# A change to a kernel

A Trainium2 kernel in raw Bass for eight cores. Each change is traced through the code before it is run; then its result is given, and at the end why.

## The inputs

The reference program's inputs, by name, type and shape, before any split over the cores:

~~~text
dense_ctx: float32 [2048, 16]
ids: int32 [2048, 32]
tbl_0: float32 [12500, 256]
tbl_1: float32 [1000, 256]
tbl_2: float32 [1250, 256]
tbl_3: float32 [12500, 256]
tbl_4: float32 [1250, 256]
tbl_5: float32 [1250, 256]
tbl_6: float32 [1000, 256]
tbl_7: float32 [12500, 256]
tbl_8: float32 [12500, 256]
tbl_9: float32 [1250, 256]
tbl_10: float32 [1250, 256]
tbl_11: float32 [1250, 256]
tbl_12: float32 [1250, 256]
tbl_13: float32 [1250, 256]
tbl_14: float32 [1250, 256]
tbl_15: float32 [1250, 256]
tbl_16: float32 [1250, 256]
tbl_17: float32 [12500, 256]
tbl_18: float32 [1000, 256]
tbl_19: float32 [1250, 256]
tbl_20: float32 [12500, 256]
tbl_21: float32 [12500, 256]
tbl_22: float32 [1250, 256]
tbl_23: float32 [1000, 256]
tbl_24: float32 [1000, 256]
tbl_25: float32 [1000, 256]
tbl_26: float32 [1250, 256]
tbl_27: float32 [1250, 256]
tbl_28: float32 [1000, 256]
tbl_29: float32 [1250, 256]
tbl_30: float32 [1250, 256]
tbl_31: float32 [1000, 256]
W_top1: float32 [512, 512]
b_top1: float32 [512]
W_top2: float32 [512, 256]
b_top2: float32 [256]
W_top3: float32 [256, 1]
~~~

## The kernel

This version passes the check below. Parts that the changes do not touch are left out, as marked.

~~~python
from contextlib import ExitStack
import concourse.bass as bass
from concourse import mybir
P = 128
F32 = mybir.dt.float32
F32R = mybir.dt.float32r
I32 = mybir.dt.int32
U32 = mybir.dt.uint32
ALU = mybir.AluOpType
ACT = mybir.ActivationFunctionType
CORES = 8
N_FEAT = 32
DEPTH = 256
HALVES = DEPTH // P
N_DENSE = 16
TILES = 2
ROWS = TILES * P
LOOKED = (1, 6, 18, 23, 24, 25)
N_LOOK = len(LOOKED)
GATHERED = tuple(f for f in range(N_FEAT) if f not in LOOKED)
F = len(GATHERED)
SLOTS = GATHERED + LOOKED
ROW_TILES = 8
CHUNKS = 2 * N_LOOK
CHUNK_TILES = ROW_TILES // 2
GATHERS = ROWS * F // P
UNITS = GATHERS // 2
UNIT = 2 * P
LAST_UNIT = UNITS - 1
SPLIT_FROM = 1
SPLIT_CHUNK = 2 * SPLIT_FROM
PART_RING = 3
assert UNITS * UNIT == ROWS * F
X_RING = 28
PACE = 320
PACE_LAST, LAST_GATHERS = 80, 4
ONEHOT_RING = 4
STAGE_RING = 8
QUAD = P // N_FEAT
Q = P // QUAD
QUADS = TILES * Q
GROUP = 4
TILE_GROUPS = Q // GROUP
K_TILES = 4
B = 8
BLOCKS = ((8, 0), (16, 0), (24, 0), (24, 16))
SQUARES = (8, 24)
EARLY_BLOCKS, LATE_BLOCKS = (1, 2), (0, 3)
T_COLUMNS = (slice(16, 24), slice(24, 32), slice(0, 16))
T_PIECES = len(T_COLUMNS)
WARM_FIRST, WARM_IDS, WARM_LAST = 16, 8, 8
FIRST_CHUNKS = 3
LOOK_AT = {0: tuple(range(FIRST_CHUNKS)), **{step: (FIRST_CHUNKS + step - 1,) for step in range(1, CHUNKS - FIRST_CHUNKS + 1)}}
DOTS_FROM = CHUNKS - FIRST_CHUNKS
ONEHOTS_AHEAD = 2
QUADS_A_STEP = 5
def copied_at(step):
    if step < DOTS_FROM:
        return (step - 1,) if step > 0 else ()
    return (step - 1, step) if step == DOTS_FROM else (step,)
def quads_until(step):
    if step < DOTS_FROM:
        return 0
    whole = UNIT * min(step, UNITS) // F // QUAD
    return whole if step >= UNITS else min(whole, QUADS_A_STEP * (step - DOTS_FROM + 1))
HALF_QUADS = (UNIT * LAST_UNIT + P) // F // QUAD
assert QUADS - GROUP < HALF_QUADS < QUADS
GROUP_STARTS = (*range(0, QUADS, GROUP), HALF_QUADS, QUADS)
GROUPS = len(GROUP_STARTS) - 1
GROUPS_UNTIL_TILE = (TILE_GROUPS, GROUPS)
PAIR = 2 * N_FEAT
PAIRED_FROM = 13
def group_of(q):
    g = max(g for g in range(GROUPS) if GROUP_STARTS[g] <= q)
    return g, q - GROUP_STARTS[g], GROUP_STARTS[g + 1] - GROUP_STARTS[g]
def groups_until(step):
    return sum(end <= quads_until(step) for end in GROUP_STARTS[1:])
FIRST_DONE = next(step for step in range(UNITS) if quads_until(step) >= Q)
STAGES = (None, None, "turn", "layer1a", "layer1b", "layer2", "layer3")
FIRST_TILE_AT = {FIRST_DONE + k: what for k, what in enumerate(STAGES)}
LAYER1_PARTS = {"layer1a": (0, 1), "layer1b": (2, 3)}
def by_dve(u):
    if u <= DOTS_FROM:
        return u % 2 == 0
    if FIRST_DONE < u <= FIRST_DONE + 2:
        return False
    return u % 2 == 0 and u != LAST_UNIT
def copied_by_dve(u):
    return sum(by_dve(v) or v == LAST_UNIT for v in range(u))
def copied_by_act(u):
    return sum(not by_dve(v) for v in range(u))
def unit_spans(u, at=0, end=UNIT):
    spans = []
    while at < end:
        row, slot = divmod(UNIT * u + at, F)
        left = end - at
        if slot or left < F:
            piece = (at, row, 1, slot, min(F - slot, left))
        else:
            piece = (at, row, left // F, 0, F)
        spans.append(piece)
        at += piece[2] * piece[4]
    return spans
def row_places():
    return [(q // Q, Q * j + q % Q) for q in range(QUADS) for j in range(QUAD)]
def operand_rows():
    def row(a, b):
        i, m = sorted((SLOTS[a], SLOTS[b]))
        return i * (2 * N_FEAT - i - 1) // 2 + (m - i - 1)
    n_pairs = N_FEAT * (N_FEAT - 1) // 2
    rows = []
# ... lines 112 to 122 left out
def build(nc, ids, ids_looked, joined, tables, dense, w1, b1, w2, b2, w3, y):
    H1, H2 = w1.shape[2], w2.shape[2]
    M1, M2 = H1 // P, H2 // P
    TABLE_P = tables[0].shape[0]
    TABLE_SPLIT = TABLE_P // 16 * 16
    with ExitStack() as ctx:
        def sb(name, shape, dt=F32):
            return ctx.enter_context(nc.sbuf_tensor(name, shape, dt))
        def ps(name, shape):
            return ctx.enter_context(nc.psum_tensor(name, shape, F32))
        def sem(name):
            return ctx.enter_context(nc.semaphore(name))
        ids_sb = sb("ids_sb", [P, 2, GATHERS], I32)
        rows_sb = sb("rows_sb", [P, GATHERS], U32)
        X = sb("X", [P, X_RING, DEPTH])
        pace = sb("pace", [P, PACE])
        XT = sb("XT", [P, HALVES, ROWS, N_FEAT])
        ids_row = XT[0:1, 0, 0:N_LOOK * ROWS // N_FEAT, :].bitcast(I32).rearrange("p b f -> p (b f)").rearrange("p (n r) -> p n r", n=N_LOOK)
        ids_f32 = sb("ids_f32", [1, N_LOOK, ROWS], F32R)
        ones = sb("ones", [1, P], F32R)
        ones_f32 = sb("ones_f32", [1, P])
        row_of = sb("row_of", [P, ROW_TILES])
        stage = [sb(f"stage{k}", [P, CHUNK_TILES, DEPTH]) for k in range(STAGE_RING)]
        def chunk_of(q):
            return stage[q % STAGE_RING][0:TABLE_P, :, :]
        onehot = [sb(f"onehot{k}", [P, CHUNK_TILES, ROWS], F32R) for k in range(ONEHOT_RING)]
        part_hi = [sb(f"part_hi{k}", [P, CHUNK_TILES, DEPTH], F32R) for k in range(PART_RING)]
        part_lo = [sb(f"part_lo{k}", [P, CHUNK_TILES, DEPTH], F32R) for k in range(PART_RING)]
        Z = sb("Z", [P, N_FEAT, Q])
        T = sb("T", [P, 2, N_FEAT, N_FEAT // 2])
        TT = sb("TT", [P, K_TILES, P])
        h1 = sb("h1", [P, M1, P])
        h2 = sb("h2", [P, M2, P])
        y_sb = sb("y_sb", [1, TILES, P])
# ... lines 157 to 162 left out
        ident = sb("ident", [P, P])
        below = sb("below", [P, B, B])
        xt_ps = [ps(f"xt_ps{k}", [P, HALVES, UNIT]) for k in range(2)]
        dots_ps = [ps(f"dots_ps{k}", [P, GROUP, P]) for k in range(2)]
        def turned_rows(u, h):
            return xt_ps[u % 2][:, h, :]
        def last_rows(e, h):
            if e == 0:
                return xt_ps[LAST_UNIT % 2][:, h, 0:P]
            return (xt_ps[1 - LAST_UNIT % 2][:, 0, 0:P], banks[0][:, 0, :])[h]
        banks = [ps(f"bank{k}", [P, 4, P]) for k in range(4)]
        look_ps = [[banks[h][:, 2 * k:2 * k + 2, :].rearrange("p a b -> p (a b)") for h in range(HALVES)] for k in range(2)]
        PAIR_TILES = CHUNK_TILES // 2
# ... lines 176 to 179 left out
        TURNED_AT = {EARLY_BLOCKS[0]: (0, 0), EARLY_BLOCKS[1]: (1, 0), LATE_BLOCKS[0]: (2, 0), LATE_BLOCKS[1]: (2, 1)}
        H2_BANK = (0, 1)
        Y_BANK = 2
        WARM_BANK, WARM_BANK_EARLY = 3, 1
        ids_ps = [dots_ps[n // 2 % 2][:, 2 * (n % 2):2 * (n % 2) + 2, :].rearrange("p a b -> p (a b)") for n in range(N_LOOK)]
        ID_PAIRS = (N_LOOK + 1) // 2
        ids_landed = sem("ids_landed")
        ids_row_landed = sem("ids_row_landed")
        ids_f32_ready = sem("ids_f32_ready")
        ones_ready = sem("ones_ready")
        ids_spread = sem("ids_spread")
        chunk_landed = [sem(f"chunk_landed{q}") for q in range(CHUNKS)]
        dense_landed = sem("dense_landed")
        w1_landed = sem("w1_landed")
        w2_landed = sem("w2_landed")
        small_landed = sem("small_landed")
        gathered = [sem(f"gathered{g}") for g in range(GATHERS)]
        paced = sem("paced")
        rows_ready = sem("rows_ready")
        row_of_ready = sem("row_of_ready")
        onehot_ready = sem("onehot_ready")
        looked_up = sem("looked_up")
        hi_ready = sem("hi_ready")
        x_staged = sem("x_staged")
        lo_ready = sem("lo_ready")
        looked_stored = sem("looked_stored")
        ident_zeroed = sem("ident_zeroed")
        ident_ready = sem("ident_ready")
        below_ready = sem("below_ready")
        turned = sem("turned")
        xt_by_dve = sem("xt_by_dve")
        xt_by_act = sem("xt_by_act")
        dots_done = sem("dots_done")
        z_by_dve = sem("z_by_dve")
        z_by_act = sem("z_by_act")
# ... lines 215 to 231 left out
        def _(sp):
            def load_chunk(q):
                n, c = divmod(q, 2)
                if q >= STAGE_RING:
                    freed = q - STAGE_RING
                    if freed < SPLIT_CHUNK:
                        sp.wait_ge(looked_up, HALVES * (freed + 1))
                    else:
                        sp.wait_ge(x_staged, 2 * (freed - SPLIT_CHUNK + 1))
                for rows in (slice(0, TABLE_SPLIT), slice(TABLE_SPLIT, TABLE_P)):
                    sp.dma_start(stage[q % STAGE_RING][rows, :, :],
                                 tables[n][rows, CHUNK_TILES * c:CHUNK_TILES * (c + 1), :]).then_inc(chunk_landed[q], 16)
            sp.dma_start(ids_sb[:, :, :], ids).then_inc(ids_landed, 16)
            sp.dma_start(ids_row[:, :, :], ids_looked).then_inc(ids_row_landed, 16)
            for q in range(CHUNKS):
                load_chunk(q)
            sp.dma_start(dense_sb[:, :, :], dense).then_inc(dense_landed, 16)
            sp.dma_start(w1_sb[:, :, :], w1).then_inc(w1_landed, 16)
            sp.dma_start(w2_sb[:, :, :], w2).then_inc(w2_landed, 16)
            sp.dma_start(b1_sb[:, :], b1).then_inc(small_landed, 16)
            sp.dma_start(b2_sb[:, :], b2).then_inc(small_landed, 16)
            sp.dma_start(w3_sb[:, :], w3).then_inc(small_landed, 16)
            sp.wait_ge(y_ready, TILES)
            sp.dma_start(y, y_sb[:, :, :].rearrange("o t b -> o (t b)")).then_inc(y_stored, 16)
            sp.wait_ge(y_stored, 16)
        @block.gpsimd
        def _(pool):
            pool.iota(row_of[:, :], pattern=[[1, ROW_TILES]], base=0, channel_multiplier=ROW_TILES,
                      allow_small_or_imprecise_dtypes=True).then_inc(row_of_ready, 1)
            pool.memset(ones_f32[:, :], 1.0).then_inc(ones_ready, 1)
            pool.memset(ident[:, :], 0.0).then_inc(ident_zeroed, 1)
            pool.wait_ge(ident_zeroed, 1)
            pool.affine_select(out=ident[:, :], in_=ident[:, :], compare_op=ALU.not_equal, fill=1.0,
                               base=0, pattern=[[-1, P]], channel_multiplier=1).then_inc(ident_ready, 1)
            pool.memset(below[:, :, :], 1.0).then_inc(below_ready, 1)
            pool.wait_ge(below_ready, 1)
            pool.affine_select(out=below[:, :, :], in_=below[:, :, :], compare_op=ALU.is_gt, fill=0.0, base=0,
                               pattern=[[1, B], [-1, B]], channel_multiplier=0).then_inc(below_ready, 1)
            pool.wait_ge(rows_ready, 1)
            for g in range(GATHERS):
                if g > 0:
                    if g >= X_RING and g % 2 == 0:
                        pool.wait_ge(turned, (g - X_RING) // 2 + 1)
                    length = PACE_LAST if g >= GATHERS - LAST_GATHERS else PACE
                    pool.memset(pace[:, 0:length], 0.0).then_inc(paced, 1)
                    pool.wait_ge(paced, g)
                pool.indirect_dma_start(
                    X[:, g % X_RING, :], None, joined, bass.IndirectOffsetOnAxis(rows_sb[:, g:g + 1], 0)
                ).then_inc(gathered[g], 16)
        @block.tensor
        def _(pe):
            def wait_copied(u):
                if copied_by_dve(u):
                    pe.wait_ge(xt_by_dve, copied_by_dve(u))
                if copied_by_act(u):
                    pe.wait_ge(xt_by_act, copied_by_act(u))
            def turn_unit(u):
                if u >= 2:
                    wait_copied(u - 1)
                for e in range(2):
                    g = 2 * u + e
                    pe.wait_ge(gathered[g], 16)
                    for h in range(HALVES):
                        last = pe.transpose(turned_rows(u, h)[:, e * P:(e + 1) * P], X[:, g % X_RING, h * P:(h + 1) * P],
                                            ident[:, :])
                last.then_inc(turned, 1)
            def turn_half(e):
                if e == 0:
                    wait_copied(LAST_UNIT - 1)
                else:
                    wait_copied(LAST_UNIT)
                    pe.wait_ge(y_ready, 1)
                g = 2 * LAST_UNIT + e
                pe.wait_ge(gathered[g], 16)
                for h in range(HALVES):
                    last = pe.transpose(last_rows(e, h), X[:, g % X_RING, h * P:(h + 1) * P], ident[:, :])
                last.then_inc(turned, 1)
            def keep_warm(turns, bank):
                for _ in range(turns):
                    pe.transpose(banks[bank][:, 0, :], ident[:, :], ident[:, :])
            def spread_ids(pair):
                if pair >= 2:
                    pe.wait_ge(onehot_ready, 4 * (pair - 1))
                tables_left = min(2, N_LOOK - 2 * pair)
                pe.matmul(dots_ps[pair % 2][:, 0:2 * tables_left, :].rearrange("p a b -> p (a b)"), ones[:, :],
                          ids_f32[:, 2 * pair:2 * pair + tables_left, :].rearrange("p n b -> p (n b)"),
                          start=True, stop=True).then_inc(ids_spread, 1)
            def look_up(q):
                n, c = divmod(q, 2)
                pe.wait_ge(chunk_landed[q], 32)
                pe.wait_ge(onehot_ready, q + 1)
                if n < SPLIT_FROM:
                    for h in range(HALVES):
                        if c == 0 and n > 0:
                            pe.wait_ge(looked_stored, HALVES * (n - 1) + h + 1)
                        for r in range(CHUNK_TILES):
                            last = pe.matmul(look_ps[n % 2][h], chunk_of(q)[:, r, h * P:(h + 1) * P],
                                             onehot[q % ONEHOT_RING][0:TABLE_P, r, :].bitcast(F32),
                                             start=(c == 0 and r == 0), stop=(c == 1 and r == CHUNK_TILES - 1))
                        last.then_inc(looked_up, 1)
                    return
                at = q - SPLIT_CHUNK
                for part, ready, count in ((part_hi, hi_ready, at + 1), (part_lo, lo_ready, 2 * at + 2)):
                    pe.wait_ge(ready, count)
                    for h in range(HALVES):
                        if c == 0 and part is part_hi:
                            pe.wait_ge(looked_stored, HALVES * (n - 1) + h + 1)
                        for r in range(CHUNK_TILES):
                            last = pe.matmul(look_ps[n % 2][h], part[q % PART_RING][0:TABLE_P, r, h * P:(h + 1) * P],
                                             onehot[q % ONEHOT_RING][0:TABLE_P, r, :],
                                             start=(c == 0 and part is part_hi and r == 0),
                                             stop=(c == 1 and part is part_lo and r == CHUNK_TILES - 1))
                        if part is part_lo:
                            last.then_inc(looked_up, 1)
            def dots(first, end):
                for q in range(first, end):
                    g, place, size = group_of(q)
                    if q == 0:
                        pe.wait_ge(looked_stored, HALVES * N_LOOK)
                    if g >= 2 and place == 0:
                        pe.wait_ge(z_by_dve, g - 1)
                        pe.wait_ge(z_by_act, g - 1)
                    for h in range(HALVES):
                        if g >= PAIRED_FROM:
                            for p in range(QUAD // 2):
                                rows = XT[:, h, QUAD * q + 2 * p:QUAD * q + 2 * (p + 1), :].rearrange("p b f -> p (b f)")
                                last = pe.matmul(dots_ps[g % 2][PAIR * p:PAIR * (p + 1), place, 0:PAIR], rows, rows,
                                                 start=(h == 0), stop=(h == HALVES - 1))
                            continue
                        rows = XT[:, h, QUAD * q:QUAD * (q + 1), :].rearrange("p b f -> p (b f)")
                        last = pe.matmul(dots_ps[g % 2][:, place, :], rows, rows,
                                         start=(h == 0), stop=(h == HALVES - 1))
                    if place == size - 1:
                        last.then_inc(dots_done, 1)
            def turn_c(t, blocks):
                if t > 0:
                    pe.wait_ge(y_ready, t)
                for k in blocks:
                    bank, place = TURNED_AT[k]
                    m0, i0 = BLOCKS[k]
                    if k in EARLY_BLOCKS:
                        pe.wait_ge(z_turned, T_PIECES * t + EARLY_BLOCKS.index(k) + 1)
                    else:
                        pe.wait_ge(t_ready, t + 1)
                    pe.transpose(turn_banks[t][bank][:, place, :], T[:, i0 // (2 * B), m0:m0 + B, :].rearrange("p m i -> p (m i)"),
                                 ident[:, :]).then_inc(c_turned, 1)
            def layer1(t, m, blocks):
                for k in blocks:
                    if k in EARLY_BLOCKS:
                        pe.wait_ge(tt_by_act, len(EARLY_BLOCKS) * t + EARLY_BLOCKS.index(k) + 1)
                    else:
                        pe.wait_ge(tt_by_dve, t + 1)
                    last = pe.matmul(banks[m][:, m, :], w1_sb[:, k, m * P:(m + 1) * P], TT[:, k, :],
                                     start=(k == EARLY_BLOCKS[0]), stop=(k == LATE_BLOCKS[-1]))
                if LATE_BLOCKS[-1] in blocks:
                    last.then_inc(h1_summed, 1)
            def layer2(t):
                for k in range(M1):
                    if k == 0:
                        pe.wait_ge(h1_by_dve, M1 // 2 * t + 1)
                    pe.wait_ge((h1_by_act, h1_by_dve)[k % 2], M1 // 2 * t + k // 2 + 1)
                    for m in range(M2):
                        last = pe.matmul(banks[H2_BANK[m]][:, m, :], w2_sb[:, k, m * P:(m + 1) * P], h1[:, k, :],
                                         start=(k == 0), stop=(k == M1 - 1))
                        if k == M1 - 1:
                            last.then_inc(h2_summed, 1)
            def layer3(t):
                for k in range(M2):
                    pe.wait_ge((h2_by_act, h2_by_dve)[k], t + 1)
                    last = pe.matmul(banks[Y_BANK][0:1, 3, :], w3_sb[:, k:k + 1], h2[:, k, :],
                                     start=(k == 0), stop=(k == M2 - 1))
                last.then_inc(y_summed, 1)
            pe.wait_ge(ident_ready, 1)
            keep_warm(WARM_FIRST, WARM_BANK_EARLY)
            for pair in range(2):
                pe.wait_ge(ids_f32_ready, pair + 2)
                spread_ids(pair)
            keep_warm(WARM_IDS, WARM_BANK_EARLY)
            for step in range(UNITS):
                for q in LOOK_AT.get(step, ()):
                    look_up(q)
                    if q % 4 == 3 and q // 4 + 2 < ID_PAIRS:
                        spread_ids(q // 4 + 2)
                if step != LAST_UNIT:
                    turn_unit(step)
                else:
                    turn_half(0)
                if quads_until(step) > quads_until(step - 1):
                    wait_copied(step)
                    dots(quads_until(step - 1), quads_until(step))
                what = FIRST_TILE_AT.get(step)
                if what == "turn":
                    turn_c(0, EARLY_BLOCKS + LATE_BLOCKS)
                if what == "layer1a":
# ... lines 426 to 432 left out
                if what == "layer3":
                    layer3(0)
            pe.wait_ge(xt_by_dve, copied_by_dve(LAST_UNIT) + 1)
            dots(quads_until(UNITS - 1), HALF_QUADS)
            turn_half(1)
            pe.wait_ge(xt_by_dve, copied_by_dve(LAST_UNIT) + 2)
            pe.wait_ge(xt_by_act, copied_by_act(UNITS))
            dots(HALF_QUADS, QUADS)
            keep_warm(WARM_LAST, WARM_BANK)
# ... lines 442 to 451 left out
        def copy_turned(engine_copy, u):
            for at, row, rows, slot, slots in unit_spans(u):
                done = engine_copy(XT[:, :, row:row + rows, slot:slot + slots],
                                   xt_ps[u % 2][:, :, at:at + rows * slots].rearrange("p h (b f) -> p h b f", f=slots))
            return done
        def copy_last_turned(engine_copy, e, h):
            for at, row, rows, slot, slots in unit_spans(LAST_UNIT, e * P, (e + 1) * P):
                done = engine_copy(XT[:, h, row:row + rows, slot:slot + slots],
                                   last_rows(e, h)[:, at - e * P:at - e * P + rows * slots].rearrange("p (b f) -> p b f", f=slots))
            return done
        def copy_dots(engine_copy, g, samples):
            first, size = GROUP_STARTS[g] % Q, GROUP_STARTS[g + 1] - GROUP_STARTS[g]
            for j in samples:
                lanes = slice(N_FEAT * j, N_FEAT * (j + 1))
                at = N_FEAT * (j % 2) if g >= PAIRED_FROM else N_FEAT * j
                done = engine_copy(Z[lanes, :, first:first + size].rearrange("p m q -> p q m"),
                                   dots_ps[g % 2][lanes, 0:size, at:at + N_FEAT])
            return done
        @block.vector
        def _(dve):
            def make_onehot(q):
                n, c = divmod(q, 2)
                if c == 0:
                    dve.wait_ge(ids_spread, n // 2 + 1)
                if q >= ONEHOT_RING:
                    dve.wait_ge(looked_up, HALVES * (q - ONEHOT_RING + 1))
                rows = row_of[0:TABLE_P, CHUNK_TILES * c:CHUNK_TILES * (c + 1)].rearrange("p (r o) -> p r o", o=1)
                each = ids_ps[n][0:TABLE_P, :].rearrange("p (o b) -> p o b", o=1)
                shape = [TABLE_P, CHUNK_TILES, ROWS]
                dve.tensor_tensor(onehot[q % ONEHOT_RING][0:TABLE_P, :, :], each.broadcast_to(shape), rows.broadcast_to(shape),
                                  ALU.is_equal).then_inc(onehot_ready, 1)
            def make_lo(q):
                at = q - SPLIT_CHUNK
                if at >= PART_RING:
                    dve.wait_ge(looked_up, HALVES * (q - PART_RING + 1))
                dve.wait_ge(hi_ready, at + 1)
                for b in range(2):
                    tiles = slice(PAIR_TILES * b, PAIR_TILES * (b + 1))
                    dve.wait_ge(x_staged, 2 * at + b + 1)
                    dve.tensor_tensor(part_lo[q % PART_RING][0:TABLE_P, tiles, :], x_ps[b][0:TABLE_P],
                                      part_hi[q % PART_RING][0:TABLE_P, tiles, :].bitcast(F32),
                                      ALU.subtract).then_inc(lo_ready, 1)
            def group_dots(g):
                dve.wait_ge(dots_done, g + 1)
                copy_dots(dve.tensor_copy, g, range(0, QUAD // 2)).then_inc(z_by_dve, 1)
            def turn_z(t):
                dve.wait_ge(z_by_dve, GROUPS_UNTIL_TILE[t])
                dve.wait_ge(z_by_act, GROUPS_UNTIL_TILE[t])
                if t > 0:
                    dve.wait_ge(c_turned, K_TILES * t)
                for columns in T_COLUMNS:
                    dve.transpose(T[:, :, columns, :].rearrange("p c m i -> p m c i"), Z[:, columns, :]).then_inc(z_turned, 1)
                if t == 0:
                    dve.wait_ge(below_ready, 2)
                    dve.wait_ge(dense_landed, 16)
                dve.wait_ge(z_turned, T_PIECES * (t + 1))
                def square(m):
                    return T[:, m // (2 * B), m:m + B, m % (2 * B):m % (2 * B) + B]
                for m in SQUARES:
                    done = dve.copy_predicated(square(m), below[:, :, :].bitcast(U32), square(m - B))
                done.then_inc(squares_set, 1)
                dve.wait_ge(squares_set, t + 1)
                for s, m in enumerate(SQUARES):
                    half = T[:, m // (2 * B), :, :].rearrange("p m i -> p (m i)")
                    at = m * 2 * B + m % (2 * B)
                    diagonal = half[:, at:at + (B - 1) * (2 * B + 1) + 1:2 * B + 1]
                    done = dve.tensor_copy(diagonal, dense_sb[:, t, B * s:B * s + B])
                done.then_inc(t_ready, 1)
            def operand(t):
                dve.wait_ge(c_turned, K_TILES * (t + 1))
                dve.tensor_copy(TT[:, 0:K_TILES:3, :], turn_banks[t][2][:, 0:2, :]).then_inc(tt_by_dve, 1)
            def relu1(t, m):
                dve.wait_ge(h1_summed, M1 * t + m + 1)
                dve.tensor_scalar(h1[:, m, :], banks[m][:, m, :], b1_sb[:, m:m + 1], 0.0,
                                  ALU.add, ALU.max).then_inc(h1_by_dve, 1)
            def relu2(t):
                m = 1
                dve.wait_ge(h2_summed, M2 * t + m + 1)
                dve.tensor_scalar(h2[:, m, :], banks[H2_BANK[m]][:, m, :], b2_sb[:, m:m + 1], 0.0,
                                  ALU.add, ALU.max).then_inc(h2_by_dve, 1)
# ... lines 532 to 536 left out
            for step in range(UNITS):
                for q in LOOK_AT.get(step, ()):
                    if ONEHOT_RING <= q + ONEHOTS_AHEAD < CHUNKS:
                        make_onehot(q + ONEHOTS_AHEAD)
                    if q >= SPLIT_CHUNK:
                        make_lo(q)
                for u in copied_at(step):
                    if by_dve(u):
                        dve.wait_ge(turned, u + 1)
                        copy_turned(dve.tensor_copy, u).then_inc(xt_by_dve, 1)
                if step == LAST_UNIT:
                    dve.wait_ge(turned, UNITS)
                    for h in range(HALVES):
                        done = copy_last_turned(dve.tensor_copy, 0, h)
                    done.then_inc(xt_by_dve, 1)
                for g in range(groups_until(step - 1), groups_until(step)):
                    group_dots(g)
                    if g == TILE_GROUPS - 1:
                        turn_z(0)
                what = FIRST_TILE_AT.get(step)
                if what == "turn":
                    operand(0)
                if what == "layer1a":
# ... lines 560 to 563 left out
                if what == "layer2":
                    relu2(0)
            dve.wait_ge(turned, UNITS + 1)
            copy_last_turned(dve.tensor_copy, 1, 0).then_inc(xt_by_dve, 1)
            for g in range(groups_until(UNITS - 1), GROUPS):
# ... lines 569 to 575 left out
        def _(act):
            def copy(dst, src):
                return act.activation(dst, src, ACT.Copy)
            def make_hi(q):
                at = q - SPLIT_CHUNK
                act.wait_ge(chunk_landed[q], 32)
                if at >= PART_RING:
                    act.wait_ge(looked_up, HALVES * (q - PART_RING + 1))
                copy(part_hi[q % PART_RING][0:TABLE_P], chunk_of(q)).then_inc(hi_ready, 1)
                for b in range(2):
                    if at > 0:
                        act.wait_ge(lo_ready, 2 * (at - 1) + b + 1)
                    copy(x_ps[b][0:TABLE_P], chunk_of(q)[:, PAIR_TILES * b:PAIR_TILES * (b + 1), :]).then_inc(x_staged, 1)
            def store_looked(n):
                for h in range(HALVES):
                    act.wait_ge(looked_up, HALVES * (2 * n + 1) + h + 1)
                    copy(XT[:, h, :, F + n], look_ps[n % 2][h]).then_inc(looked_stored, 1)
            def group_dots(g):
                act.wait_ge(dots_done, g + 1)
                if g == TILE_GROUPS:
                    act.wait_ge(z_turned, T_PIECES)
                copy_dots(copy, g, range(QUAD // 2, QUAD)).then_inc(z_by_act, 1)
            def operand(t):
                for e, k in enumerate(EARLY_BLOCKS):
                    act.wait_ge(c_turned, K_TILES * t + e + 1)
                    copy(TT[:, k, :], turn_banks[t][e][:, 0, :]).then_inc(tt_by_act, 1)
            def relu1(t, m):
                act.wait_ge(h1_summed, M1 * t + m + 1)
                act.activation(h1[:, m, :], banks[m][:, m, :], ACT.Relu,
                               bias=b1_sb[:, m:m + 1]).then_inc(h1_by_act, 1)
            def relu2(t):
                m = 0
                act.wait_ge(h2_summed, M2 * t + m + 1)
                act.activation(h2[:, m, :], banks[H2_BANK[m]][:, m, :], ACT.Relu,
                               bias=b2_sb[:, m:m + 1]).then_inc(h2_by_act, 1)
            def out(t):
                act.wait_ge(y_summed, t + 1)
                copy(y_sb[:, t, :], banks[Y_BANK][0:1, 3, :]).then_inc(y_ready, 1)
            act.wait_ge(ones_ready, 1)
            copy(ones[:, :], ones_f32[:, :]).then_inc(ids_f32_ready, 1)
            act.wait_ge(ids_row_landed, 16)
            for tables_of in (slice(0, 2), slice(2, N_LOOK)):
                copy(ids_f32[:, tables_of, :], ids_row[:, tables_of, :]).then_inc(ids_f32_ready, 1)
            for step in range(UNITS):
                for q in LOOK_AT.get(step, ()):
                    if q >= SPLIT_CHUNK:
# ... lines 622 to 624 left out
                for u in copied_at(step):
                    if u == DOTS_FROM:
                        store_looked(N_LOOK - 1)
                    if u != LAST_UNIT and not by_dve(u):
                        act.wait_ge(turned, u + 1)
                        copy_turned(copy, u).then_inc(xt_by_act, 1)
                for g in range(groups_until(step - 1), groups_until(step)):
                    group_dots(g)
                what = FIRST_TILE_AT.get(step)
                if what == "turn":
                    operand(0)
                if what == "layer1a":
                    act.wait_ge(small_landed, 48)
                for m in LAYER1_PARTS.get(what, ()):
                    if m % 2 == 0:
# ... lines 640 to 642 left out
                if what == "layer3":
                    out(0)
            act.wait_ge(turned, UNITS + 1)
            copy_last_turned(copy, 1, 1).then_inc(xt_by_act, 1)
            for g in range(groups_until(UNITS - 1), GROUPS):
                group_dots(g)
# ... lines 649 to 653 left out
def kernel(**inputs):
# ... lines 655 to 659 left out
    def given(name, parts):
        parts = [np.ascontiguousarray(a) for a in parts]
        for arrays, a in zip(per_core, parts):
            arrays[name] = a
        return nc.dram_tensor(name, parts[0].shape, mybir.dt.from_np(parts[0].dtype), kind="ExternalInput").ap()
    def same(name, a):
        return given(name, [np.ascontiguousarray(a)] * CORES)
    joined = [np.asarray(inputs[f"tbl_{f}"]) for f in GATHERED]
    before = np.cumsum([0] + [t.shape[0] for t in joined[:-1]]).astype(np.int32)
    def pairs(a):
        return a.reshape(GATHERS, P).T
    ids_in = np.asarray(inputs["ids"])
    assert ids_in.shape[0] == CORES * ROWS
    ids = ids_in[:, list(GATHERED)].reshape(CORES, ROWS, F)
    before = pairs(np.broadcast_to(before, (ROWS, F)))
    ids = given("ids", [np.stack([pairs(ids[c]), before], axis=1) for c in range(CORES)])
    ids_looked = given("ids_looked", list(ids_in[:, list(LOOKED)].reshape(CORES, ROWS, N_LOOK).transpose(0, 2, 1)[:, None]))
    joined = same("joined", np.concatenate(joined, axis=0))
    tables = [np.asarray(inputs[f"tbl_{f}"]) for f in LOOKED]
    tables = [same(f"tbl_{f}", t.reshape(-1, ROW_TILES, DEPTH)) for f, t in zip(LOOKED, tables)]
    tile, lane = np.array(row_places()).T
    dense_in = np.asarray(inputs["dense_ctx"]).reshape(CORES, ROWS, N_DENSE)
    dense = np.empty((CORES, P, TILES, N_DENSE), dense_in.dtype)
    dense[:, lane, tile] = dense_in
    dense = given("dense_ctx", list(dense))
    def by_partition(w):
        return w.reshape(-1, P, w.shape[1]).transpose(1, 0, 2)
# ... lines 687 to 691 left out
    y = nc.dram_tensor("y", (1, ROWS), F32, kind="ExternalOutput").ap()
# ... lines 693 to 697 left out
~~~

## The check

Each version is built for the chip and then run in the instruction-level simulator with its race detector on. The run must end, and the outputs must be finite and agree with the reference within bounds. A version can fail by a data race, a semaphore race, a deadlock, NaN or inf, wrong values, a read of memory that it has not written, or a refusal by the build. The simulator fills memory that was never written with NaN and refuses most reads of bytes that still belong to an earlier tile.

## Change 1, to the kernel above

~~~diff
--- before.py
+++ after.py
@@ -15,27 +15,45 @@
 N_DENSE = 16
 TILES = 2
 ROWS = TILES * P
-LOOKED = (1, 6, 18, 23, 24, 25)
-N_LOOK = len(LOOKED)
-GATHERED = tuple(f for f in range(N_FEAT) if f not in LOOKED)
-F = len(GATHERED)
-SLOTS = GATHERED + LOOKED
+LOOKED = (1, 6, 18, 23, 24)
+SWING = (25, 28, 31)
+N_LOOK, N_SWING = len(LOOKED), len(SWING)
+GATHERED = tuple(f for f in range(N_FEAT) if f not in LOOKED + SWING)
+SLOTS = GATHERED + SWING + LOOKED
+F_OF_TILE = (len(GATHERED) + N_SWING, len(GATHERED))
+LOOK_SLOT = F_OF_TILE[0]
+SWING_SLOT = F_OF_TILE[1]
 ROW_TILES = 8
 CHUNKS = 2 * N_LOOK
+ALL_CHUNKS = CHUNKS + 2 * N_SWING
 CHUNK_TILES = ROW_TILES // 2
-GATHERS = ROWS * F // P
-UNITS = GATHERS // 2
+GATHERS = sum(F_OF_TILE)
 UNIT = 2 * P
+UNITS = (GATHERS + 1) // 2
 LAST_UNIT = UNITS - 1
+FIRST_TILE_END = P * F_OF_TILE[0]
 SPLIT_FROM = 1
 SPLIT_CHUNK = 2 * SPLIT_FROM
 PART_RING = 3
-assert UNITS * UNIT == ROWS * F
-X_RING = 28
+STAGE_RING = 7
+assert GATHERS % 2 == 1 and FIRST_TILE_END % UNIT == P
+def unit_start(u):
+    return 0 if u == 0 else P + UNIT * (u - 1)
+def unit_size(u):
+    return P if u == 0 else UNIT
+def unit_gathers(u):
+    return (0,) if u == 0 else (2 * u - 1, 2 * u)
+def unit_of(g):
+    return (g + 1) // 2
+def place_of(at):
+    if at < FIRST_TILE_END:
+        f = F_OF_TILE[0]
+        return at // f, at % f, f
+    f, at = F_OF_TILE[1], at - FIRST_TILE_END
+    return P + at // f, at % f, f
+X_RING = 24
 PACE = 320
-PACE_LAST, LAST_GATHERS = 80, 4
 ONEHOT_RING = 4
-STAGE_RING = 8
 QUAD = P // N_FEAT
 Q = P // QUAD
 QUADS = TILES * Q
@@ -48,12 +66,18 @@
 EARLY_BLOCKS, LATE_BLOCKS = (1, 2), (0, 3)
 T_COLUMNS = (slice(16, 24), slice(24, 32), slice(0, 16))
 T_PIECES = len(T_COLUMNS)
-WARM_FIRST, WARM_IDS, WARM_LAST = 16, 8, 8
+WARM_FIRST, WARM_IDS, WARM_LAST = 20, 14, 8
 FIRST_CHUNKS = 3
 LOOK_AT = {0: tuple(range(FIRST_CHUNKS)), **{step: (FIRST_CHUNKS + step - 1,) for step in range(1, CHUNKS - FIRST_CHUNKS + 1)}}
 DOTS_FROM = CHUNKS - FIRST_CHUNKS
 ONEHOTS_AHEAD = 2
 QUADS_A_STEP = 5
+SWING_FROM = DOTS_FROM + 1
+SWING_AT = {SWING_FROM + k: CHUNKS + k for k in range(2 * N_SWING)}
+SWING_TAKE_AT = {SWING_FROM + 2 * n + 2: n for n in range(N_SWING)}
+SWING_STORE_AT = {SWING_FROM + 2 * n + 3: n for n in range(N_SWING)}
+SECOND_TILE_FROM = SWING_FROM + 2 * N_SWING + 1
+SWING_ONEHOT_FROM = 2
 def copied_at(step):
     if step < DOTS_FROM:
         return (step - 1,) if step > 0 else ()
@@ -61,15 +85,20 @@
 def quads_until(step):
     if step < DOTS_FROM:
         return 0
-    whole = UNIT * min(step, UNITS) // F // QUAD
-    return whole if step >= UNITS else min(whole, QUADS_A_STEP * (step - DOTS_FROM + 1))
-HALF_QUADS = (UNIT * LAST_UNIT + P) // F // QUAD
+    if step >= UNITS:
+        return QUADS
+    row, _, _ = place_of(unit_start(step) + unit_size(step))
+    whole = row // QUAD
+    if step < SECOND_TILE_FROM:
+        whole = min(whole, Q)
+    return min(whole, QUADS_A_STEP * (step - DOTS_FROM + 1))
+HALF_QUADS = place_of(unit_start(LAST_UNIT) + P)[0] // QUAD
 assert QUADS - GROUP < HALF_QUADS < QUADS
 GROUP_STARTS = (*range(0, QUADS, GROUP), HALF_QUADS, QUADS)
 GROUPS = len(GROUP_STARTS) - 1
 GROUPS_UNTIL_TILE = (TILE_GROUPS, GROUPS)
 PAIR = 2 * N_FEAT
-PAIRED_FROM = 13
+PAIRED_FROM = GROUPS - 2
 def group_of(q):
     g = max(g for g in range(GROUPS) if GROUP_STARTS[g] <= q)
     return g, q - GROUP_STARTS[g], GROUP_STARTS[g + 1] - GROUP_STARTS[g]
@@ -89,15 +118,16 @@
     return sum(by_dve(v) or v == LAST_UNIT for v in range(u))
 def copied_by_act(u):
     return sum(not by_dve(v) for v in range(u))
-def unit_spans(u, at=0, end=UNIT):
+def unit_spans(u, at=0, end=None):
+    end = unit_size(u) if end is None else end
     spans = []
     while at < end:
-        row, slot = divmod(UNIT * u + at, F)
+        row, slot, f = place_of(unit_start(u) + at)
         left = end - at
-        if slot or left < F:
-            piece = (at, row, 1, slot, min(F - slot, left))
+        if slot or left < f:
+            piece = (at, row, 1, slot, min(f - slot, left))
         else:
-            piece = (at, row, left // F, 0, F)
+            piece = (at, row, left // f, 0, f)
         spans.append(piece)
         at += piece[2] * piece[4]
     return spans
@@ -137,8 +167,9 @@
         X = sb("X", [P, X_RING, DEPTH])
         pace = sb("pace", [P, PACE])
         XT = sb("XT", [P, HALVES, ROWS, N_FEAT])
-        ids_row = XT[0:1, 0, 0:N_LOOK * ROWS // N_FEAT, :].bitcast(I32).rearrange("p b f -> p (b f)").rearrange("p (n r) -> p n r", n=N_LOOK)
-        ids_f32 = sb("ids_f32", [1, N_LOOK, ROWS], F32R)
+        IDS = N_LOOK * ROWS + N_SWING * P
+        ids_row = XT[0:1, 0, 0:IDS // N_FEAT, :].bitcast(I32).rearrange("p b f -> p (b f)")
+        ids_f32 = sb("ids_f32", [1, IDS], F32R)
         ones = sb("ones", [1, P], F32R)
         ones_f32 = sb("ones_f32", [1, P])
         row_of = sb("row_of", [P, ROW_TILES])
@@ -148,6 +179,8 @@
         onehot = [sb(f"onehot{k}", [P, CHUNK_TILES, ROWS], F32R) for k in range(ONEHOT_RING)]
         part_hi = [sb(f"part_hi{k}", [P, CHUNK_TILES, DEPTH], F32R) for k in range(PART_RING)]
         part_lo = [sb(f"part_lo{k}", [P, CHUNK_TILES, DEPTH], F32R) for k in range(PART_RING)]
+        swing_onehot = [sb(f"swing_onehot{k}", [P, CHUNK_TILES, P], F32R) for k in range(2 * N_SWING)]
+        swing_rows = [sb(f"swing_rows{k}", [P, DEPTH]) for k in range(2)]
         Z = sb("Z", [P, N_FEAT, Q])
         T = sb("T", [P, 2, N_FEAT, N_FEAT // 2])
         TT = sb("TT", [P, K_TILES, P])
@@ -181,14 +214,21 @@
         H2_BANK = (0, 1)
         Y_BANK = 2
         WARM_BANK, WARM_BANK_EARLY = 3, 1
-        ids_ps = [dots_ps[n // 2 % 2][:, 2 * (n % 2):2 * (n % 2) + 2, :].rearrange("p a b -> p (a b)") for n in range(N_LOOK)]
-        ID_PAIRS = (N_LOOK + 1) // 2
+        def ids_at(bank, first, count):
+            return dots_ps[bank][:, :, :].rearrange("p a b -> p (a b)")[:, first:first + count]
+        ids_ps = [ids_at(n // 2 % 2, ROWS * (n % 2), ROWS) for n in range(N_LOOK)]
+        swing_ids_ps = [ids_at(0, ROWS, P), ids_at(0, ROWS + P, P), ids_at(1, 0, P)]
+        SWING_IDS_SPREAD = (3, 3, 4)
+        IDS_A_SPREAD = 2 * ROWS
+        SPREADS = (IDS + IDS_A_SPREAD - 1) // IDS_A_SPREAD
+        def swing_sums(n):
+            return banks[n % 2][:, 0:HALVES, :].rearrange("p a b -> p (a b)")
         ids_landed = sem("ids_landed")
         ids_row_landed = sem("ids_row_landed")
         ids_f32_ready = sem("ids_f32_ready")
         ones_ready = sem("ones_ready")
         ids_spread = sem("ids_spread")
-        chunk_landed = [sem(f"chunk_landed{q}") for q in range(CHUNKS)]
+        chunk_landed = [sem(f"chunk_landed{q}") for q in range(ALL_CHUNKS)]
         dense_landed = sem("dense_landed")
         w1_landed = sem("w1_landed")
         w2_landed = sem("w2_landed")
@@ -203,6 +243,10 @@
         x_staged = sem("x_staged")
         lo_ready = sem("lo_ready")
         looked_stored = sem("looked_stored")
+        swing_onehot_ready = sem("swing_onehot_ready")
+        swing_taken = sem("swing_taken")
+        swing_turned = sem("swing_turned")
+        swing_stored = sem("swing_stored")
         ident_zeroed = sem("ident_zeroed")
         ident_ready = sem("ident_ready")
         below_ready = sem("below_ready")
@@ -242,8 +286,8 @@
                     sp.dma_start(stage[q % STAGE_RING][rows, :, :],
                                  tables[n][rows, CHUNK_TILES * c:CHUNK_TILES * (c + 1), :]).then_inc(chunk_landed[q], 16)
             sp.dma_start(ids_sb[:, :, :], ids).then_inc(ids_landed, 16)
-            sp.dma_start(ids_row[:, :, :], ids_looked).then_inc(ids_row_landed, 16)
-            for q in range(CHUNKS):
+            sp.dma_start(ids_row[:, :], ids_looked).then_inc(ids_row_landed, 16)
+            for q in range(ALL_CHUNKS):
                 load_chunk(q)
             sp.dma_start(dense_sb[:, :, :], dense).then_inc(dense_landed, 16)
             sp.dma_start(w1_sb[:, :, :], w1).then_inc(w1_landed, 16)
@@ -270,10 +314,9 @@
             pool.wait_ge(rows_ready, 1)
             for g in range(GATHERS):
                 if g > 0:
-                    if g >= X_RING and g % 2 == 0:
-                        pool.wait_ge(turned, (g - X_RING) // 2 + 1)
-                    length = PACE_LAST if g >= GATHERS - LAST_GATHERS else PACE
-                    pool.memset(pace[:, 0:length], 0.0).then_inc(paced, 1)
+                    if g >= X_RING:
+                        pool.wait_ge(turned, unit_of(g - X_RING) + 1)
+                    pool.memset(pace[:, :], 0.0).then_inc(paced, 1)
                     pool.wait_ge(paced, g)
                 pool.indirect_dma_start(
                     X[:, g % X_RING, :], None, joined, bass.IndirectOffsetOnAxis(rows_sb[:, g:g + 1], 0)
@@ -288,8 +331,7 @@
             def turn_unit(u):
                 if u >= 2:
                     wait_copied(u - 1)
-                for e in range(2):
-                    g = 2 * u + e
+                for e, g in enumerate(unit_gathers(u)):
                     pe.wait_ge(gathered[g], 16)
                     for h in range(HALVES):
                         last = pe.transpose(turned_rows(u, h)[:, e * P:(e + 1) * P], X[:, g % X_RING, h * P:(h + 1) * P],
@@ -301,7 +343,7 @@
                 else:
                     wait_copied(LAST_UNIT)
                     pe.wait_ge(y_ready, 1)
-                g = 2 * LAST_UNIT + e
+                g = unit_gathers(LAST_UNIT)[e]
                 pe.wait_ge(gathered[g], 16)
                 for h in range(HALVES):
                     last = pe.transpose(last_rows(e, h), X[:, g % X_RING, h * P:(h + 1) * P], ident[:, :])
@@ -309,12 +351,11 @@
             def keep_warm(turns, bank):
                 for _ in range(turns):
                     pe.transpose(banks[bank][:, 0, :], ident[:, :], ident[:, :])
-            def spread_ids(pair):
-                if pair >= 2:
-                    pe.wait_ge(onehot_ready, 4 * (pair - 1))
-                tables_left = min(2, N_LOOK - 2 * pair)
-                pe.matmul(dots_ps[pair % 2][:, 0:2 * tables_left, :].rearrange("p a b -> p (a b)"), ones[:, :],
-                          ids_f32[:, 2 * pair:2 * pair + tables_left, :].rearrange("p n b -> p (n b)"),
+            def spread_ids(k):
+                if k >= 2:
+                    pe.wait_ge(onehot_ready, 4 * (k - 1))
+                count = min(IDS_A_SPREAD, IDS - IDS_A_SPREAD * k)
+                pe.matmul(ids_at(k % 2, 0, count), ones[:, :], ids_f32[:, IDS_A_SPREAD * k:IDS_A_SPREAD * k + count],
                           start=True, stop=True).then_inc(ids_spread, 1)
             def look_up(q):
                 n, c = divmod(q, 2)
@@ -343,10 +384,31 @@
                                              stop=(c == 1 and part is part_lo and r == CHUNK_TILES - 1))
                         if part is part_lo:
                             last.then_inc(looked_up, 1)
+            def look_up_swing(q):
+                n, c = divmod(q - CHUNKS, 2)
+                pe.wait_ge(hi_ready, q - SPLIT_CHUNK + 1)
+                pe.wait_ge(lo_ready, 2 * (q - SPLIT_CHUNK) + 2)
+                if c == 0 and n >= 2:
+                    pe.wait_ge(swing_stored, n - 1)
+                for r in range(CHUNK_TILES):
+                    for part in (part_hi, part_lo):
+                        last = pe.matmul(swing_sums(n), swing_onehot[q - CHUNKS][0:TABLE_P, r, :],
+                                         part[q % PART_RING][0:TABLE_P, r, :],
+                                         start=(c == 0 and r == 0 and part is part_hi),
+                                         stop=(c == 1 and r == CHUNK_TILES - 1 and part is part_lo))
+                last.then_inc(looked_up, HALVES)
+            def turn_swing(n):
+                pe.wait_ge(swing_taken, n + 1)
+                for h in range(HALVES):
+                    last = pe.transpose(banks[n % 2][:, h, :], swing_rows[n % 2][:, h * P:(h + 1) * P], ident[:, :])
+                last.then_inc(swing_turned, 1)
             def dots(first, end):
                 for q in range(first, end):
                     g, place, size = group_of(q)
+                    if q == Q:
+                        pe.wait_ge(swing_stored, N_SWING)
                     if q == 0:
+                        pe.wait_ge(swing_onehot_ready, 2 * N_SWING)
                         pe.wait_ge(looked_stored, HALVES * N_LOOK)
                     if g >= 2 and place == 0:
                         pe.wait_ge(z_by_dve, g - 1)
@@ -403,14 +465,14 @@
                 last.then_inc(y_summed, 1)
             pe.wait_ge(ident_ready, 1)
             keep_warm(WARM_FIRST, WARM_BANK_EARLY)
-            for pair in range(2):
-                pe.wait_ge(ids_f32_ready, pair + 2)
-                spread_ids(pair)
+            for k in range(2):
+                pe.wait_ge(ids_f32_ready, k + 2)
+                spread_ids(k)
             keep_warm(WARM_IDS, WARM_BANK_EARLY)
             for step in range(UNITS):
                 for q in LOOK_AT.get(step, ()):
                     look_up(q)
-                    if q % 4 == 3 and q // 4 + 2 < ID_PAIRS:
+                    if q % 4 == 3:
                         spread_ids(q // 4 + 2)
                 if step != LAST_UNIT:
                     turn_unit(step)
@@ -419,6 +481,10 @@
                 if quads_until(step) > quads_until(step - 1):
                     wait_copied(step)
                     dots(quads_until(step - 1), quads_until(step))
+                if step in SWING_TAKE_AT:
+                    turn_swing(SWING_TAKE_AT[step])
+                if step in SWING_AT:
+                    look_up_swing(SWING_AT[step])
                 what = FIRST_TILE_AT.get(step)
                 if what == "turn":
                     turn_c(0, EARLY_BLOCKS + LATE_BLOCKS)
@@ -480,6 +546,19 @@
                 shape = [TABLE_P, CHUNK_TILES, ROWS]
                 dve.tensor_tensor(onehot[q % ONEHOT_RING][0:TABLE_P, :, :], each.broadcast_to(shape), rows.broadcast_to(shape),
                                   ALU.is_equal).then_inc(onehot_ready, 1)
+            def make_swing_onehot(k):
+                n, c = divmod(k, 2)
+                dve.wait_ge(ids_spread, SWING_IDS_SPREAD[n])
+                rows = row_of[0:TABLE_P, CHUNK_TILES * c:CHUNK_TILES * (c + 1)].rearrange("p (r o) -> p r o", o=1)
+                each = swing_ids_ps[n][0:TABLE_P, :].rearrange("p (o b) -> p o b", o=1)
+                shape = [TABLE_P, CHUNK_TILES, P]
+                dve.tensor_tensor(swing_onehot[k][0:TABLE_P, :, :], each.broadcast_to(shape), rows.broadcast_to(shape),
+                                  ALU.is_equal).then_inc(swing_onehot_ready, 1)
+            def take_swing(n):
+                dve.wait_ge(looked_up, HALVES * (CHUNKS + 2 * n + 2))
+                if n >= 2:
+                    dve.wait_ge(swing_turned, n - 1)
+                dve.tensor_copy(swing_rows[n % 2][:, :], swing_sums(n)).then_inc(swing_taken, 1)
             def make_lo(q):
                 at = q - SPLIT_CHUNK
                 if at >= PART_RING:
@@ -540,6 +619,8 @@
                         make_onehot(q + ONEHOTS_AHEAD)
                     if q >= SPLIT_CHUNK:
                         make_lo(q)
+                if SWING_ONEHOT_FROM <= step < SWING_ONEHOT_FROM + 2 * N_SWING:
+                    make_swing_onehot(step - SWING_ONEHOT_FROM)
                 for u in copied_at(step):
                     if by_dve(u):
                         dve.wait_ge(turned, u + 1)
@@ -553,6 +634,10 @@
                     group_dots(g)
                     if g == TILE_GROUPS - 1:
                         turn_z(0)
+                if step in SWING_TAKE_AT:
+                    take_swing(SWING_TAKE_AT[step])
+                if step + 1 in SWING_AT:
+                    make_lo(SWING_AT[step + 1])
                 what = FIRST_TILE_AT.get(step)
                 if what == "turn":
                     operand(0)
@@ -586,10 +671,13 @@
                     if at > 0:
                         act.wait_ge(lo_ready, 2 * (at - 1) + b + 1)
                     copy(x_ps[b][0:TABLE_P], chunk_of(q)[:, PAIR_TILES * b:PAIR_TILES * (b + 1), :]).then_inc(x_staged, 1)
+            def store_swing(n):
+                act.wait_ge(swing_turned, n + 1)
+                copy(XT[:, :, P:ROWS, SWING_SLOT + n], banks[n % 2][:, 0:HALVES, :]).then_inc(swing_stored, 1)
             def store_looked(n):
                 for h in range(HALVES):
                     act.wait_ge(looked_up, HALVES * (2 * n + 1) + h + 1)
-                    copy(XT[:, h, :, F + n], look_ps[n % 2][h]).then_inc(looked_stored, 1)
+                    copy(XT[:, h, :, LOOK_SLOT + n], look_ps[n % 2][h]).then_inc(looked_stored, 1)
             def group_dots(g):
                 act.wait_ge(dots_done, g + 1)
                 if g == TILE_GROUPS:
@@ -614,8 +702,8 @@
             act.wait_ge(ones_ready, 1)
             copy(ones[:, :], ones_f32[:, :]).then_inc(ids_f32_ready, 1)
             act.wait_ge(ids_row_landed, 16)
-            for tables_of in (slice(0, 2), slice(2, N_LOOK)):
-                copy(ids_f32[:, tables_of, :], ids_row[:, tables_of, :]).then_inc(ids_f32_ready, 1)
+            for some in (slice(0, IDS_A_SPREAD), slice(IDS_A_SPREAD, IDS)):
+                copy(ids_f32[:, some], ids_row[:, some]).then_inc(ids_f32_ready, 1)
             for step in range(UNITS):
                 for q in LOOK_AT.get(step, ()):
                     if q >= SPLIT_CHUNK:
@@ -628,8 +716,12 @@
                     if u != LAST_UNIT and not by_dve(u):
                         act.wait_ge(turned, u + 1)
                         copy_turned(copy, u).then_inc(xt_by_act, 1)
+                if step in SWING_STORE_AT:
+                    store_swing(SWING_STORE_AT[step])
                 for g in range(groups_until(step - 1), groups_until(step)):
                     group_dots(g)
+                if step + 1 in SWING_AT:
+                    make_hi(SWING_AT[step + 1])
                 what = FIRST_TILE_AT.get(step)
                 if what == "turn":
                     operand(0)
@@ -664,19 +756,24 @@
         return nc.dram_tensor(name, parts[0].shape, mybir.dt.from_np(parts[0].dtype), kind="ExternalInput").ap()
     def same(name, a):
         return given(name, [np.ascontiguousarray(a)] * CORES)
-    joined = [np.asarray(inputs[f"tbl_{f}"]) for f in GATHERED]
+    joined_of = SLOTS[:F_OF_TILE[0]]
+    joined = [np.asarray(inputs[f"tbl_{f}"]) for f in joined_of]
     before = np.cumsum([0] + [t.shape[0] for t in joined[:-1]]).astype(np.int32)
-    def pairs(a):
-        return a.reshape(GATHERS, P).T
+    def by_gather(a):
+        flat = [a[P * t:P * (t + 1), :f].ravel() for t, f in enumerate(F_OF_TILE)]
+        return np.concatenate(flat).reshape(GATHERS, P).T
     ids_in = np.asarray(inputs["ids"])
     assert ids_in.shape[0] == CORES * ROWS
-    ids = ids_in[:, list(GATHERED)].reshape(CORES, ROWS, F)
-    before = pairs(np.broadcast_to(before, (ROWS, F)))
-    ids = given("ids", [np.stack([pairs(ids[c]), before], axis=1) for c in range(CORES)])
-    ids_looked = given("ids_looked", list(ids_in[:, list(LOOKED)].reshape(CORES, ROWS, N_LOOK).transpose(0, 2, 1)[:, None]))
+    ids_in = ids_in.reshape(CORES, ROWS, N_FEAT)
+    before = by_gather(np.broadcast_to(before, (ROWS, len(joined_of))))
+    ids = given("ids", [np.stack([by_gather(ids_in[c][:, list(joined_of)]), before], axis=1) for c in range(CORES)])
+    def looked_ids(a):
+        parts = [a[:, f] for f in LOOKED] + [a[P:, f] for f in SWING]
+        return np.concatenate(parts)[None]
+    ids_looked = given("ids_looked", [looked_ids(ids_in[c]) for c in range(CORES)])
     joined = same("joined", np.concatenate(joined, axis=0))
-    tables = [np.asarray(inputs[f"tbl_{f}"]) for f in LOOKED]
-    tables = [same(f"tbl_{f}", t.reshape(-1, ROW_TILES, DEPTH)) for f, t in zip(LOOKED, tables)]
+    tables = [np.asarray(inputs[f"tbl_{f}"]) for f in LOOKED + SWING]
+    tables = [same(f"tbl_{f}", t.reshape(-1, ROW_TILES, DEPTH)) for f, t in zip(LOOKED + SWING, tables)]
     tile, lane = np.array(row_places()).T
     dense_in = np.asarray(inputs["dense_ctx"]).reshape(CORES, ROWS, N_DENSE)
     dense = np.empty((CORES, P, TILES, N_DENSE), dense_in.dtype)
~~~

### Trace

1. Diff, hunk by hunk.
   - Constants: five looked tables, three "swing" tables (tile 0 gathered, tile 1 looked up), `F_OF_TILE=(27,24)`, `GATHERS=51`, `UNITS=26`, `LAST_UNIT=25`, `CHUNKS=10`, `ALL_CHUNKS=16`, rings `X_RING=24` and `STAGE_RING=7`.
   - Unit helpers: unit 0 has 128 places, later units 256.
   - Step tables: `DOTS_FROM=7`, `SWING_AT` steps 8..13 for chunks 10..15, takes at 10, 12, 14, stores at 11, 13, 15, `SECOND_TILE_FROM=15`.
   - `quads_until`, `HALF_QUADS`, `PAIRED_FROM`, `unit_spans` rewritten.
   - SBUF: flat `ids_row` and `ids_f32`, new `swing_onehot`, `swing_rows`. PSUM: `swing_ids_ps` in `dots_ps`, `swing_sums` in banks 0 and 1. Four new semaphores.
   - SP loads 16 chunks; Pool paces uniformly and waits for `turned` on every reuse.
   - PE, DVE and ACT gain swing functions; host arrays are repacked.

2. SBUF. Does it fit? X 24576, pace 1280, XT 65536, ids_f32 6656, ones pair 1024, stage 28672, onehot 16384, parts 24576, swing_onehot 12288, swing_rows 2048, Z 4096, T 4096, TT 2048, h1 2048, h2 1024, y 1024, ident 512, below 256: 198144. With M1=4 and M2=2, the weights are 8192+4096, and ids, rows, dense and small vectors about 800. The sum is about 211240 against about 212,800 (the Trainium skill's SBUF page: about 208 KiB usable). The weight declarations are left out, but on these sizes it fits narrowly.

3. Ids. `IDS=1664`. Spread 2 covers places 1024..1535: table 4 at 0, swings 0 and 1 at 256 and 384 of `dots_ps[0]`. Spread 3 puts swing 2 at 0 of `dots_ps[1]`. `swing_ids_ps` matches. Spread 2 follows chunk 3 with `onehot_ready>=4`; spread 3 follows chunk 7 with `onehot_ready>=8`, so the overwritten ids have been read. `make_swing_onehot` runs on DVE steps 2..7, waiting for `ids_spread` 3, 3 or 4, which PE reaches at steps 1 and 5. Before `dots` first writes these banks, `pe.wait_ge(swing_onehot_ready, 2 * N_SWING)` closes the overlap.

4. Swing chain. Chunk 10: ACT and DVE split it at the end of step 7, PE sums it at step 8, chunk 11 at step 9. `looked_up` is then 20+4=24, equal to `HALVES * (CHUNKS + 2)` in `take_swing(0)` at step 10. PE step 10 turns the rows, after `swing_taken>=1`, into bank 0 and starts swing 1 in bank 1. ACT stores bank 0 at step 11; swing 2 reuses bank 0 at step 12 behind `swing_stored>=1`. Last trip: take and turn at step 14, store at step 15; `dots` at q==32 waits for `swing_stored>=3`. `swing_rows[0]` is reused by swing 2 after `swing_turned>=1`. No cycle appears, and bank 0 was released by `looked_stored>=10` at step 7.

5. Rings. `load_chunk(7)` waits for chunk 0's lookup; `load_chunk(15)` has freed=8 and waits for `x_staged>=14`, chunks 2..8 fully staged. X: gather 24 waits `unit_of(0)+1=1`, gather 25 waits 2, gather 50 waits `unit_of(26)+1=14`. Those are the right `turned` counts, and Pool always waits on units PE turns without needing the waiting gather.

6. `quads_until` against its wait. The old line took `UNIT * min(step, UNITS)`, the end of unit step-1. The new line takes `place_of(unit_start(step) + unit_size(step))`, the end of unit step itself. The PE code still does `wait_copied(step)` and `dots(quads_until(step - 1), quads_until(step))`, and `copied_by_dve(u)` and `copied_by_act(u)` sum over `range(u)`, leaving out unit `step`. Does `QUADS_A_STEP` hide the extra unit?
   - Step 7: end 1920, row 71, 17 quads, capped to 5. Hidden.
   - Step 10: end 2688, row 99, 24 quads, capped to 20; rows 0..79 reach place 2159, inside unit 9's end of 2432. Hidden.
   - Step 11: end 2944, row 109, 27 quads, capped to 25. Quad 24 holds rows 96..99; row 99 ends at place 2699. Unit 10 ends at 128+2560=2688. So slots 15..26 of row 99 come from unit 11, which `wait_copied(11)` does not cover.

7. Can another wait order unit 11 before quad 24? Unit 11 is odd, so ACT copies it at step 11 after `act.wait_ge(turned, 12)`; its first span is exactly row 99, slots 15..26. Quad 24 opens group 6, so PE waits `z_by_dve>=5` and `z_by_act>=5`, groups 0..4. `groups_until(10)=5`, so ACT produced these at or before step 10, ahead of copy 11. The other increments of ACT and DVE that PE has waited for (`hi_ready` for chunk 12, `swing_taken>=1`) are from step 10 or earlier. So the matmul read `XT[:, h, 96:100, :]` and ACT's write to row 99 are unordered. Five quads of matmuls may let the copy land first in time, but no semaphore makes it so.

8. Later trips. Step 12 reaches 29 quads, rows up to 115, place 3131; unit 11 ends at 2944. Quads 27 and 28 need unit 12, a DVE copy, with only units 0..11 awaited. The wait for group 7 is `z_by_* >= 6`, groups 0..5, also issued earlier. Step 13 reads up to row 127, needing unit 13, with units up to 12 awaited.

9. Last trip. `quads_until(25)`: end 6528 gives row 256, 64 quads. `quads_until(24)`: end 6272, row 245, 61 quads. At step 25 PE runs `turn_half(0)` then `dots(61, 64)`, before `turn_half(1)` is issued. Rows 250.. in gathered slots have not been written, on every schedule. Afterwards `dots(quads_until(UNITS - 1), HALF_QUADS)` is `dots(64, 62)`, empty, and `dots(62, 64)` repeats the last group and increments `dots_done` again. This place would fail even if the earlier overlaps happened to land well.

10. Remaining places. `by_gather` flattens 128×27 then 128×24, agreeing with `place_of`; the swing ids are `a[P:, f]`; `store_swing` writes slots 24..26 of rows 128..255, and `store_looked` slots 27..31. `swing_sums` is 256 fp32 columns in one bank, legal by the Trainium skill's PSUM page. `FIRST_DONE` is 13, so the turn stage falls at step 15, after the swing wait in `dots`.

11. Weighing. The earliest fault is the unordered ACT write and PE read of `XT` row 99 at step 11, repeated with larger pieces at steps 12 and 13. The missing order exists on every schedule. The reads of unwritten rows at step 25 come later. The forecast is a data race on `XT` reported first; a read of memory that it has not written, at step 12 or 25, is the alternative.

Verdict before the run: it fails with a data race (chance of passing: 3 in 100).

### Result

The version failed with a data race.

~~~text
RaceCondition: Single-core race (core 0)
WRITE(XT) without proper synchronization with prior op READ(XT) which is PE instruction #303, but this WRITE is only synchronized with PE instructions through #294.
Prior Instruction I-821 :  PE Matmult wait:S[z_by_act]>=5 out=[dt.float32@dots_ps0_set:[[512, 128], [1, 128]]] in=[dt.float32@XT_set+3072:[[16384, 128], [1, 128]], dt.float32@XT_set+3072:[[16384, 128], [1, 128]]] start_tensor_calc=True stop_tensor_calc=False tile_size=(128, 128) tile_position=(0, 0) 
Current Instruction I-1663 : ACT Activation wait:S[turned]>=12 out=[dt.float32@XT_set+3183:[[16384, 128], [8192, 2], [1, 12]]] in=[dt.float32@xt_ps1_set:[[512, 128], [256, 2], [1, 12]], 0, 1, 0] func=ActivationFunctionType.Copy 
~~~

## Trying a fix

Steps 6 and 7 found this: I-1663, ACT's copy of unit 11 after turned>=12, writes row 99 from XT+3183, while I-821 reads rows 96..99 from XT+3072. Steps 8 and 9 share the fault, so one cut to unit_start(step) mends all.

~~~diff
--- before.py
+++ after.py
@@ -88,5 +88,5 @@
     if step >= UNITS:
         return QUADS
-    row, _, _ = place_of(unit_start(step) + unit_size(step))
+    row, _, _ = place_of(unit_start(step))
     whole = row // QUAD
     if step < SECOND_TILE_FROM:
~~~

Step 11 now ends at place 2688, row 99, quad 24, all inside units 0..10 that wait_copied(11) covers. Steps 12 to 14 reach 27, 29 and 32 quads, step 25 reaches 61, and HALF_QUADS stays 62. FIRST_DONE moves to 14, so by_dve and the layer stages shift; turn falls at step 16, behind the swing wait of step 15. A slip in the swing chain hidden so far is the main risk, though its counts agree. Chance of passing: 88 in 100.

The patched version passed the check.

The run bears out the forecast: the step-11 race is gone, and no second fault showed in the swing chain or the later stages. The patched version was not run on a chip. The patch cures the fault and keeps the whole swing scheme. It gives up the quads reached one unit early, so the first tile's stages start a step later. A later wait before `dots` would not alone mend step 25, whose quads need the second half of unit 25.

## Why change 1 failed

The deciding rule is that quads released at a step may use only units that the wait before `dots` counts. It comes from the code: `wait_copied(step)` takes its counts from sums over `range(u)`, which stop below unit `step`.

The kernel before the change kept to it, since `UNIT * min(step, UNITS)` is the end of unit `step - 1`.

A chip could be harmed: no semaphore puts the copy before the matmul, and the Trainium skill's overview calls unsynchronised access to the same memory a real hazard. Not run on a chip.

The trace in hindsight. Steps 6 and 7 decided it, and the message bore them out. Step 2 rested on the left-out weight and small-vector declarations; the patched version, with the same buffers, built and passed, which settles its space doubt for the build. The further faults of steps 8 and 9 were not what the failing run reported. The patched version has neither: `quads_until(25)` becomes 61 (place 6272, row 245), so step 25 no longer runs quads 61 to 63, and the later `dots(61, 62)` is not empty.

To carry over. When a change rewrites how far a consumer may run at each step, compare that bound, cap included, at every step up to the last (step 11 here is still capped, at 25 of 27 quads, and already one unit too far) with the producers that the unchanged wait counts, here units below `step`.
